# A change to a kernel

A Trainium2 kernel in raw Bass. Each change is traced through the code before it is run; then its result is given, and at the end why.

## The kernel

This version passes the check below.

~~~python
from contextlib import ExitStack
import concourse.bass as bass
from concourse import mybir
ALU = mybir.AluOpType
ACT = mybir.ActivationFunctionType
AX_X = mybir.AxisListType.X
F32 = mybir.dt.float32
I32 = mybir.dt.int32
U32 = mybir.dt.uint32
P = 128
BANK = 512
GF = 8
GS = GF // 2
T_RING = 3
SHARED_RING = 4
TURNED_RING = 6
BURST = 2
SUM_LAG = 5
LAST_SUM_LAG = 2
QUAD = 32
ORDER = ("first second",
         "turned0 cross0 turned0 cross0 first second",
         "turned0 cross1 turned1 cross0 turned0 cross1 cross1 cross0 first second",
         "cross0 turned1 cross2 turned0 cross1 turned2 cross0 turned1 turned2 cross0 turned1 turned2 first second")
PAUSE_AFTER = 4
EVAC_LEAD_0 = 2
EVAC_LEAD = 1
DVE_SHARE = {16: 7, 12: 5}
LAST_SHARE = {30: 9, 31: 11}
K_LEAD = 3
TR_STEP = (-4, -2, 4, 15)
Z_STEP = 6
MLP_STEP = {("l1", 0): (1, 11), ("l1", 1): (1, 17), ("l1", 2): (1, 21), ("l1", 3): (2, 2),
            ("l2", 0): (2, 11), ("l2", 1): (2, 18), ("l3", 0): (2, 23)}
LAST_STEP = {("l1", 0): (1, 10), ("l1", 1): (1, 13), ("l1", 2): (1, 16), ("l1", 3): (1, 18),
             ("l2", 0): (1, 21), ("l2", 1): (1, 23), ("l3", 0): (1, 26)}
def plan(fields):
    slots = []
    for h in range(fields // GF):
        f = [GF * h + x for x in range(GF)]
        n = 0
        for word in ORDER[h].split():
            if word[:-1] in ("cross", "turned"):
                kind, g, a = word[:-1], int(word[-1]), n // h
                new, old = f[2 * a:2 * a + 2], [GF * g + x for x in range(GF)]
                n += 1
                if kind == "cross":
                    slots.append(((kind, g, h, a), [[(new[x], j) for j in old] for x in (0, 1)]))
                else:
                    slots.append(((kind, g, h, a), [[(i, j) for i in old[x::2] for j in new] for x in (0, 1)]))
            elif word == "first":
                slots.append(((word, h, h, GS - 1),
                              [[(f[x], j) for j in f[2:8]] + [(f[4 + x], j) for j in f[6:8]] for x in (0, 1)]))
            else:
                slots.append(((word, h, h, GS - 1),
                              [[(f[2], j) for j in f[4:8]] + [(f[0], f[1]), (f[4], f[5])],
                               [(f[3], j) for j in f[4:8]] + [(f[3], f[2]), (f[7], f[6])]]))
    return slots
def runs(pairs):
    out = []
    for m, (i, _) in enumerate(pairs):
        if out and out[-1][0] == i:
            out[-1][2] += 1
        else:
            out.append([i, m, 1])
    return out
def z_columns(slots, dense):
    turned = [s for s, ((kind, *_), _) in enumerate(slots) if kind == "turned"]
    rest = QUAD - 2 * len(turned)
    pieces = [2 * P + QUAD * q + 2 * len(turned) + x for q in range(2 * P // QUAD) for x in range(rest)]
    dense_at, pieces = pieces[:dense], pieces[dense:]
    at, columns = 0, []
    for s, ((kind, *_), halves) in enumerate(slots):
        n = len(halves[0]) + len(halves[1])
        if kind == "turned":
            k = turned.index(s)
            columns.append([2 * P + q % 2 * P + q // 2 * QUAD + 2 * k + j for q in range(n // 2) for j in (0, 1)])
        elif n == 2 * GF and len(pieces) >= n:
            columns.append(pieces[:n])
            pieces = pieces[n:]
        else:
            columns.append(list(range(at, at + n)))
            at += n
    assert at == 2 * P and not pieces
    return columns, dense_at
def dlrm_tower(nc, dense, ids, tables, W1, b1, W2, b2, W3, KT, out):
    B, DC = dense.shape
    NF = len(tables)
    D = tables[0].shape[1]
    H1, H2 = W2.shape
    TILES = B // P
    NP = NF * (NF - 1) // 2
    GROUPS = NF // GF
    KC = W1.shape[0] // P
    M1, M2 = H1 // P, H2 // P
    SLOTS = plan(NF)
    NS = len(SLOTS)
    SIZE = [len(halves[0]) + len(halves[1]) for _, halves in SLOTS]
    K_AT = [sum(SIZE[:s]) for s in range(NS)]
    UPRIGHT = [s for s in range(NS) if SLOTS[s][0][0] != "turned"]
    TURNED = [s for s in range(NS) if SLOTS[s][0][0] == "turned"]
    Z_COLUMNS, DENSE_AT = z_columns(SLOTS, DC)
    ZB = KC - 2
    assert sum(SIZE) == NP and NP + DC == KC * P and KC == 4 and 2 * D == P and TILES % 2 == 0
    assert sorted(sum(Z_COLUMNS, DENSE_AT)) == list(range(KC * P))
    REST = QUAD - 2 * len(TURNED)
    assert len(TURNED) % BURST == 0 and DC % REST == 0
    MIXED = [n for n, s in enumerate(UPRIGHT) if Z_COLUMNS[s][0] >= ZB * P]
    LAST_MIXED = max(MIXED, default=-1)
    FIRST_BLOCK = 1 + max(n for n, s in enumerate(UPRIGHT) if Z_COLUMNS[s][0] < P)
    STEPS = TILES * NS
    first_right = [min(s for s, (k, _) in enumerate(SLOTS) if k[2] == g) for g in range(GROUPS)]
    first_own = [min(s for s, (k, _) in enumerate(SLOTS) if k[1] == k[2] == g) for g in range(GROUPS)]
    pairs = [{(min(x), max(x)) for half in halves for x in half} for _, halves in SLOTS]
    assert len(set().union(*pairs)) == NP
    last_right = [max(s for s, (k, _) in enumerate(SLOTS) if k[2] == g) for g in range(GROUPS)]
    MLPS = [(0,)] + [(2 * x - 1, 2 * x) for x in range(1, TILES // 2)] + [(TILES - 1,)]
    MLP_OF = {t: x for x, tiles in enumerate(MLPS) for t in tiles}
    upright_at = {(t, s): len(UPRIGHT) * t + n for t in range(TILES) for n, s in enumerate(UPRIGHT)}
    turned_at = {(t, s): len(TURNED) * t + n for t in range(TILES) for n, s in enumerate(TURNED)}
    bursts = len(TURNED) // BURST
    burst_at = {NS * t + TURNED[BURST * n + BURST - 1] + (LAST_SUM_LAG if t == TILES - 1 else SUM_LAG): (t, n)
                for t in range(TILES) for n in range(bursts)}
    assert len(burst_at) == TILES * bursts
    evac_at = {NS * t + TURNED[-1] + SUM_LAG: t for t in range(TILES - 1)}
    STACKS = GROUPS * GS
    UNITS = [[range(0, GS), *(range(x, x + 1) for x in range(GS, STACKS))]]
    UNITS += [[range(GS * g, GS * g + GS) for g in range(GROUPS)]] * (TILES - 1)
    def unit_of(t, stack):
        return next(n for n, unit in enumerate(UNITS[t]) if stack in unit)
    uses = []
    for n, unit in enumerate(UNITS[0]):
        g, a = unit[0] // GS, unit[0] % GS
        uses.append((first_right[g] + g * a - 1, "tr", 0, n))
    for t in range(1, TILES):
        for g in range(GROUPS):
            uses.append((NS * t + TR_STEP[g], "tr", t, g))
    for t in range(TILES - 1):
        uses.append((NS * (t + 1) + Z_STEP, "z", t, 0))
    for x, tiles in enumerate(MLPS[:-1]):
        for (what, m), at in (LAST_STEP if tiles[-1] == TILES - 2 else MLP_STEP).items():
            uses.append((NS * (tiles[-1] + at[0]) + at[1], what, x, m))
    uses.sort(key=lambda x: x[0])
    ordinal = {use[1:]: n for n, use in enumerate(uses)}
    for x, tiles in enumerate(MLPS[:-1]):
        order = [ordinal["z", t, 0] for t in tiles] + [ordinal["l1", x, m] for m in range(M1)]
        order += [ordinal["l2", x, m] for m in range(M2)] + [ordinal["l3", x, 0]]
        assert order == sorted(order) and (x == 0 or ordinal["l2", x - 1, M2 - 1] < ordinal["l1", x, 0])
    uses_at = {}
    for n, (at, *use) in enumerate(uses):
        uses_at.setdefault(at, []).append((n, *use))
    ctx = ExitStack()
    with ctx:
        def sb(name, shape, dt):
            return ctx.enter_context(nc.sbuf_tensor(name, shape, dt))
        def sem(name):
            return ctx.enter_context(nc.semaphore(name))
        kst = sb("kst", [P, NP * D // 2], F32)
        E = sb("E", [P, 2, NF, D], F32)
        eT = sb("eT", [P, 2, NF // 2, P], F32)
        prod = sb("prod", [P, SHARED_RING, 2 * BANK], F32)
        prod_t = sb("prod_t", [P, TURNED_RING, 2 * BANK], F32)
        z = sb("z", [P, 2, KC * P], F32)
        zT = sb("zT", [P, 2, KC, 2 * P], F32)
        h1T = sb("h1T", [P, M1, 2 * P], F32)
        h2T = sb("h2T", [P, M2, 2 * P], F32)
        w1 = sb("w1", [P, KC, H1], F32)
        w2 = sb("w2", [P, M1, H2], F32)
        w3 = sb("w3", [P, M2], F32)
        b1c = sb("b1c", [P, M1], F32)
        b2c = sb("b2c", [P, M2], F32)
        ident = sb("ident", [P, P], F32)
        ones = sb("ones", [P, 2 * QUAD - 2], F32)
        idx = sb("idx", [P, TILES, NF], I32)
        y = sb("y", [1, B], F32)
        pause = sb("pause", [P, BANK], F32)
        T = ctx.enter_context(nc.psum_tensor("T", [P, T_RING, 2 * BANK], F32))
        psE = ctx.enter_context(nc.psum_tensor("psE", [P, BANK], F32))
        psZ = ctx.enter_context(nc.psum_tensor("psZ", [P, BANK], F32))
        idx_first = sem("idx_first")
        idx_rest = sem("idx_rest")
        gathered_0 = [sem(f"gathered_0_{x}") for x in range(STACKS)]
        gathered = [[sem(f"gathered{u}_{g}") for g in range(GROUPS)] for u in range(2)]
        dense_in = [sem(f"dense_in{u}") for u in range(2)]
        weights_in = sem("weights_in")
        k_in = [sem(f"k_in{s}") for s in range(NS)]
        ident_0 = sem("ident_0")
        ident_1 = sem("ident_1")
        z_zero = sem("z_zero")
        ones_0 = sem("ones_0")
        ones_1 = sem("ones_1")
        paused = sem("paused")
        bank_full = sem("bank_full")
        bank_free = sem("bank_free")
        t_ready = sem("t_ready")
        mult_done = sem("mult_done")
        dve_reduced = sem("dve_reduced")
        act_reduced = sem("act_reduced")
        summed = sem("summed")
        z_block_out = sem("z_block_out")
        tail_pe = sem("tail_pe")
        tail_act = sem("tail_act")
        tail_dve = sem("tail_dve")
        y_out = sem("y_out")
        def share(t, s):
            return LAST_SHARE.get(s, DVE_SHARE[SIZE[s]]) if t == TILES - 1 else DVE_SHARE[SIZE[s]]
        ends = [T[:, (STEPS - 3 + x) % T_RING, BANK * y:BANK * y + P] for x in range(3) for y in (0, 1)]
        Z_OUT, L1_OUT = (ends[0], ends[4]), (psE[:, 0:P], ends[1], ends[2], ends[3])
        L2_OUT, L3_OUT = (ends[5], psZ[:, 0:P]), ends[0]
        LAST_ZT = (len(MLPS) - 1) % 2
        def k_cols(s):
            return slice(K_AT[s] * D // 2, (K_AT[s] + SIZE[s]) * D // 2)
        def place(t, s):
            return prod[:, upright_at[t, s] % SHARED_RING, :]
        def place_turned(t, s):
            return prod_t[:, turned_at[t, s] % TURNED_RING, :]
        def s_ring(t, s):
            return (NS * t + s) % T_RING
        block = ctx.enter_context(nc.Block())
        @block.sync
        def _(sp):
            def load_k(s):
                sp.dma_start(kst[:, k_cols(s)], KT[:, k_cols(s)]).then_inc(k_in[s], 16)
            def load_dense(t):
                to = z[:, t % 2, ZB * P:ZB * P + DC // REST * QUAD].rearrange("p (q c) -> p q c", c=QUAD)[:, :, QUAD - REST:QUAD]
                sp.dma_start(to, dense[bass.ts(t, P), :].rearrange("p (q c) -> p q c", c=REST)).then_inc(dense_in[t % 2], 16)
            def store_y(x):
                start, size = MLPS[x][0] * P, len(MLPS[x]) * P
                sp.dma_start(out[:, start:start + size], y[:, start:start + size]).then_inc(y_out, 16)
            sp.dma_start(idx[:, 0, :], ids[0:P, :]).then_inc(idx_first, 16)
            for s in range(NS):
                stack = GS * SLOTS[s][0][2] + SLOTS[s][0][3] - K_LEAD
                if SLOTS[s][0][2] > 0 and (stack < 0 or SLOTS[s][0][2:] != SLOTS[s - 1][0][2:]):
                    sp.wait_ge(gathered_0[max(0, stack)], 16 * 2)
                load_k(s)
                if s == first_own[1]:
                    sp.dma_start(idx[:, 1:TILES, :], ids[P:B, :].rearrange("(t p) f -> p t f", p=P)).then_inc(idx_rest, 16)
            sp.wait_ge(z_zero, 1)
            load_dense(0)
            load_dense(1)
            sp.wait_ge(gathered_0[STACKS - 1], 16 * 2)
            sp.dma_start(w1[:, :, :], W1.rearrange("(k p) m -> p k m", p=P)).then_inc(weights_in, 16)
            sp.dma_start(w2[:, :, :], W2.rearrange("(k p) m -> p k m", p=P)).then_inc(weights_in, 16)
            sp.dma_start(w3[:, :], W3).then_inc(weights_in, 16)
            sp.dma_start(b1c[:, :], b1).then_inc(weights_in, 16)
            sp.dma_start(b2c[:, :], b2).then_inc(weights_in, 16)
            for t in range(TILES):
                if t >= 1 and t + 1 < TILES:
                    sp.wait_ge(summed, bursts * t)
                    load_dense(t + 1)
                for x, tiles in enumerate(MLPS[:-1]):
                    if ordinal["l3", x, 0] < ordinal.get(("z", t, 0), len(uses)) and (
                            t == 0 or ordinal["l3", x, 0] >= ordinal["z", t - 1, 0]):
                        sp.wait_ge(bank_free, ordinal["l3", x, 0] + 1)
                        store_y(x)
            sp.wait_ge(tail_act, 6)
            store_y(len(MLPS) - 1)
            sp.wait_ge(y_out, 16 * len(MLPS))
        @block.gpsimd
        def _(pool):
            def gather(t, f):
                u, g = t % 2, f // GF
                if t == 0 and f == 0:
                    pool.wait_ge(idx_first, 16)
                if t == 1 and f == 0:
                    pool.wait_ge(idx_rest, 16)
                if t >= 1 and NS * (t - 1) + f > 0:
                    pool.wait_ge(mult_done, NS * (t - 1) + f)
                nc.gpsimd.indirect_dma_start(
                    out=E[:, u, f, :], out_offset=None, in_=tables[f],
                    in_offset=bass.IndirectOffsetOnAxis(ap=idx[:, t, f:f + 1].bitcast(U32), axis=0),
                ).then_inc(gathered[u][g] if t else gathered_0[f // 2], 16)
            def keep_apart(n):
                if n > 0:
                    pool.wait_ge(paused, n)
                nc.gpsimd.memset(pause[:, :], 0.0).then_inc(paused, 1)
            nc.gpsimd.memset(ident[:, :], 0.0).then_inc(ident_0, 1)
            nc.gpsimd.memset(z[:, :, ZB * P:KC * P], 0.0).then_inc(z_zero, 1)
            for f in range(GF):
                gather(0, f)
                if f % PAUSE_AFTER == PAUSE_AFTER - 1:
                    keep_apart(f // PAUSE_AFTER)
            pool.wait_ge(ident_0, 1)
            nc.gpsimd.affine_select(out=ident[:, :], in_=ident[:, :], compare_op=ALU.not_equal, fill=1.0,
                                    base=0, pattern=[[-1, P]], channel_multiplier=1).then_inc(ident_1, 1)
            for f in range(GF, NF):
                gather(0, f)
                if f % PAUSE_AFTER == PAUSE_AFTER - 1:
                    keep_apart(f // PAUSE_AFTER)
            for t in range(1, TILES):
                for f in range(NF):
                    gather(t, f)
        @block.scalar
        def _(act):
            def evacuate(n, what, x, m):
                act.wait_ge(bank_full, n + 1)
                if what == "tr":
                    unit = UNITS[x][m]
                    last = nc.scalar.activation(eT[:, x % 2, unit[0]:unit[-1] + 1, :],
                                                psE[:, 0:len(unit) * P].rearrange("p (a b) -> p a b", b=P), ACT.Copy)
                elif what == "z":
                    at = MLPS[MLP_OF[x]].index(x) * P
                    last = nc.scalar.activation(zT[:, MLP_OF[x] % 2, 0:ZB, at:at + P], psE[:, 0:ZB * P].rearrange("p (k b) -> p k b", b=P), ACT.Copy)
                else:
                    size = len(MLPS[x]) * P
                    if what == "l1":
                        last = nc.scalar.activation(h1T[:, m, 0:size], psE[:, 0:size], ACT.Relu, bias=b1c[:, m:m + 1])
                    elif what == "l2":
                        last = nc.scalar.activation(h2T[:, m, 0:size], psE[:, 0:size], ACT.Relu, bias=b2c[:, m:m + 1])
                    else:
                        last = nc.scalar.activation(y[:, MLPS[x][0] * P:MLPS[x][0] * P + size], psE[0:1, 0:size], ACT.Copy)
                last.then_inc(bank_free, 1)
            def evacuate_block(t):
                at = MLPS[MLP_OF[t]].index(t) * P
                act.wait_ge(summed, bursts * (t + 1))
                nc.scalar.activation(zT[:, MLP_OF[t] % 2, ZB:KC, at:at + P], psZ[:, 0:2 * P].rearrange("p (k b) -> p k b", b=P), ACT.Copy).then_inc(z_block_out, 1)
            def reduce(t, s):
                act.wait_ge(mult_done, NS * t + s + 1)
                if t == 0 and s == UPRIGHT[0]:
                    act.wait_ge(z_zero, 1)
                if s == UPRIGHT[0] and t >= 2:
                    act.wait_ge(bank_full, ordinal["z", t - 2, 0] + 1)
                    act.wait_ge(summed, bursts * (t - 1))
                for m in range(share(t, s), SIZE[s]):
                    x = place(t, s)[:, m * D:(m + 1) * D]
                    last = nc.scalar.activation(x, x, ACT.Copy, accum_out=z[:, t % 2, Z_COLUMNS[s][m]:Z_COLUMNS[s][m] + 1])
                last.then_inc(act_reduced, 1)
            evacs_at = {}
            for at, some in uses_at.items():
                lead = EVAC_LEAD_0 if at < NS else EVAC_LEAD
                evacs_at.setdefault(max(-1, at - lead), []).extend(some)
            first_layer = True
            for n, *use in evacs_at.get(-1, []):
                evacuate(n, *use)
            for t in range(TILES):
                for s in range(NS):
                    if NS * t + s in evac_at:
                        evacuate_block(evac_at[NS * t + s])
                    for n, what, x, m in evacs_at.get(NS * t + s, []):
                        if what == "l1" and first_layer:
                            act.wait_ge(weights_in, 5 * 16)
                            first_layer = False
                        evacuate(n, what, x, m)
                    if (t, s) in upright_at:
                        reduce(t, s)
                    if (t, s) == (TILES - 1, NS - 3):
                        act.wait_ge(tail_pe, 1)
                        nc.scalar.activation(zT[:, LAST_ZT, 0, 0:P], Z_OUT[0], ACT.Copy).then_inc(tail_act, 1)
                        evacuate_block(TILES - 1)
            act.wait_ge(tail_pe, 2)
            nc.scalar.activation(zT[:, LAST_ZT, 1, 0:P], Z_OUT[1], ACT.Copy).then_inc(tail_act, 1)
            for m in (0, 2):
                act.wait_ge(tail_pe, 3 + m)
                nc.scalar.activation(h1T[:, m, 0:P], L1_OUT[m], ACT.Relu, bias=b1c[:, m:m + 1]).then_inc(tail_act, 1)
            act.wait_ge(tail_pe, 3 + M1)
            nc.scalar.activation(h2T[:, 0, 0:P], L2_OUT[0], ACT.Relu, bias=b2c[:, 0:1]).then_inc(tail_act, 1)
            act.wait_ge(tail_pe, 3 + M1 + M2)
            nc.scalar.activation(y[:, B - P:B], L3_OUT[0:1], ACT.Copy).then_inc(tail_act, 1)
        @block.vector
        def _(dve):
            def multiply(t, s):
                (kind, g, h, a), _ = SLOTS[s]
                u = t % 2
                dve.wait_ge(t_ready, NS * t + s + 1)
                if kind == "turned":
                    if t == 0 or s == first_right[h] or SLOTS[s - 1][0][0] != "turned":
                        dve.wait_ge(bank_free, ordinal["tr", t, unit_of(t, GS * h + a)] + 1)
                    n = turned_at[t, s] - TURNED_RING
                    if n >= 0:
                        dve.wait_ge(summed, n // BURST + 1)
                    j = (GF * h) // 2 + a
                    nc.vector.tensor_tensor(place_turned(t, s).rearrange("p (q b) -> p q b", b=P),
                                            T[:, s_ring(t, s), :].rearrange("p (q b) -> p q b", b=P),
                                            eT[:, u, j:j + 1, :].broadcast_to([P, 2 * GS, P]), ALU.mult).then_inc(mult_done, 1)
                    return
                if s == first_own[h]:
                    if t == 0:
                        for x in range(GS * h, GS * h + GS):
                            dve.wait_ge(gathered_0[x], 16 * 2)
                    else:
                        dve.wait_ge(gathered[u][h], 16 * GF * ((t + 1) // 2))
                before = upright_at[t, s] - SHARED_RING + 1
                if before > 0:
                    dve.wait_ge(act_reduced, before)
                    dve.wait_ge(dve_reduced, before)
                p = place(t, s)[:, 0:SIZE[s] * D].rearrange("p (x m h) -> p x m h", x=2, h=D)
                ts = T[:, s_ring(t, s), :].rearrange("p (x m h) -> p x m h", x=2, h=D)
                right = E[:, u, GF * g:GF * g + GF, :]
                def twice(a, c):
                    return right[:, a:c, :].unsqueeze(1).broadcast_to([P, 2, c - a, D])
                if kind == "cross":
                    last = nc.vector.tensor_tensor(p, ts, twice(0, GF), ALU.mult)
                elif kind == "first":
                    nc.vector.tensor_tensor(p[:, :, 0:6, :], ts[:, :, 0:6, :], twice(2, 8), ALU.mult)
                    last = nc.vector.tensor_tensor(p[:, :, 6:8, :], ts[:, :, 6:8, :], twice(6, 8), ALU.mult)
                else:
                    nc.vector.tensor_tensor(p[:, :, 0:4, :], ts[:, :, 0:4, :], twice(4, 8), ALU.mult)
                    last = nc.vector.tensor_tensor(p[:, :, 4:6, :], ts[:, :, 4:6, :],
                                                   right.rearrange("p (k f) h -> p f k h", k=2)[:, 1:3, :, :], ALU.mult)
                last.then_inc(mult_done, 1)
            def reduce(t, s):
                k, at = share(t, s), Z_COLUMNS[s][0]
                assert Z_COLUMNS[s][:k] == list(range(at, at + k))
                dve.wait_ge(mult_done, NS * t + s + 1)
                nc.vector.tensor_reduce(z[:, t % 2, at:at + k], place(t, s)[:, 0:k * D].rearrange("p (n h) -> p n h", h=D),
                                        AX_X, ALU.add).then_inc(dve_reduced, 1)
            nc.vector.memset(ones[:, :], 0.0).then_inc(ones_0, 1)
            dve.wait_ge(ones_0, 1)
            for x in (0, 1):
                nc.vector.memset(ones[x * D:x * D + D, QUAD - 2 + x:QUAD - 1 + x], 1.0).then_inc(ones_1, 1)
            for at in range(STEPS + 1):
                t, s = at // NS, at % NS
                if at < STEPS:
                    multiply(t, s)
                    if t == 0 and s == UPRIGHT[0]:
                        dve.wait_ge(z_zero, 1)
                    if s == UPRIGHT[0] and t >= 2:
                        dve.wait_ge(bank_full, ordinal["z", t - 2, 0] + 1)
                        dve.wait_ge(summed, bursts * (t - 1))
                if at >= 1 and ((at - 1) // NS, (at - 1) % NS) in upright_at:
                    reduce((at - 1) // NS, (at - 1) % NS)
            def relu(o, x, bias):
                nc.vector.tensor_scalar(o, x, bias, 0.0, ALU.add, ALU.max).then_inc(tail_dve, 1)
            for m in (1, 3):
                dve.wait_ge(tail_pe, 3 + m)
                relu(h1T[:, m, 0:P], L1_OUT[m], b1c[:, m:m + 1])
            dve.wait_ge(tail_pe, 4 + M1)
            relu(h2T[:, 1, 0:P], L2_OUT[1], b2c[:, 1:2])
        @block.tensor
        def _(pe):
            def transpose_unit(t, n):
                unit = UNITS[t][n]
                if t > 0:
                    pe.wait_ge(gathered[t % 2][n], 16 * GF * ((t + 1) // 2))
                for at, x in enumerate(unit):
                    f = 2 * x
                    if t == 0:
                        pe.wait_ge(gathered_0[x], 16 * 2)
                    last = nc.tensor.transpose(psE[:, at * P:(at + 1) * P], E[:, t % 2, f:f + 2, :].rearrange("p f h -> p (f h)"), ident[:, :])
                last.then_inc(bank_full, 1)
            def transpose_z(t):
                pe.wait_ge(dve_reduced, len(UPRIGHT) * (t + 1))
                pe.wait_ge(act_reduced, len(UPRIGHT) * (t + 1))
                for k in range(ZB):
                    last = nc.tensor.transpose(psE[:, k * P:(k + 1) * P], z[:, t % 2, k * P:(k + 1) * P], ident[:, :])
                return last
            def layer(o, w, src, blocks, part):
                for k in range(blocks)[part]:
                    last = nc.tensor.matmul(o, w(k), src[:, k, :], start=(k == 0), stop=(k == blocks - 1))
                return last
            def dense_layer(what, x, m, size, o, part=slice(None)):
                if what == "l1":
                    return layer(o, lambda k: w1[:, k, m * P:(m + 1) * P], zT[:, x % 2, :, 0:size], KC, part)
                if what == "l2":
                    return layer(o, lambda k: w2[:, k, m * P:(m + 1) * P], h1T[:, :, 0:size], M1, part)
                return layer(o[0:1], lambda k: w3[:, k:k + 1], h2T[:, :, 0:size], M2, part)
            def wait_inputs(what, x, m):
                if what == "l1" and m == 0:
                    if x == 0:
                        pe.wait_ge(weights_in, 5 * 16)
                    pe.wait_ge(z_block_out, MLPS[x][-1] + 1)
            def use_bank(n, what, x, m):
                if n > 0:
                    pe.wait_ge(bank_free, n)
                if what == "tr":
                    transpose_unit(x, m)
                elif what == "z":
                    transpose_z(x).then_inc(bank_full, 1)
                else:
                    wait_inputs(what, x, m)
                    size = len(MLPS[x]) * P
                    dense_layer(what, x, m, size, psE[:, 0:size]).then_inc(bank_full, 1)
            def products(t, s):
                (kind, g, h, a), halves = SLOTS[s]
                if t == 0:
                    pe.wait_ge(k_in[s], 16)
                if t == 0 or s == first_right[h]:
                    pe.wait_ge(bank_free, ordinal["tr", t, unit_of(t, GS * h + a)] + 1)
                if NS * t + s >= T_RING:
                    pe.wait_ge(mult_done, NS * t + s - T_RING + 1)
                at = K_AT[s] * D // 2
                if kind == "turned":
                    for m in range(GS):
                        for x in (0, 1):
                            rows = slice(x * D, x * D + D)
                            last = nc.tensor.matmul(T[:, s_ring(t, s), x * BANK + m * P:x * BANK + (m + 1) * P],
                                                    kst[rows, at + m * P:at + (m + 1) * P], eT[rows, t % 2, GS * g + m, :],
                                                    start=True, stop=True)
                    last.then_inc(t_ready, 1)
                    return
                parts = [runs(half) for half in halves]
                order = [(x, *part) for both in zip(*parts) for x, part in enumerate(both)]
                order += [(x, *part) for x in (0, 1) for part in parts[x][min(map(len, parts)):]]
                for x, i, m, w in order:
                    rows = slice(x * D, x * D + D)
                    assert i % 2 == x
                    last = nc.tensor.matmul(T[:, s_ring(t, s), x * BANK + m * D:x * BANK + (m + w) * D],
                                            eT[rows, t % 2, i // 2, :], kst[rows, at + m * D:at + (m + w) * D], start=True, stop=True)
                last.then_inc(t_ready, 1)
            def sum_burst(t, n):
                pe.wait_ge(mult_done, NS * t + TURNED[BURST * n + BURST - 1] + 1)
                if n == 0 and t == 0:
                    pe.wait_ge(ones_1, 2)
                if n == 0 and t > 0:
                    pe.wait_ge(z_block_out, t)
                if n == 0:
                    pe.wait_ge(dve_reduced, len(UPRIGHT) * t + LAST_MIXED + 1)
                    pe.wait_ge(act_reduced, len(UPRIGHT) * t + LAST_MIXED + 1)
                    pe.wait_ge(dense_in[t % 2], 16 * (t // 2 + 1))
                    for k in (0, 1):
                        nc.tensor.matmul(psZ[:, k * P:(k + 1) * P], z[:, t % 2, (ZB + k) * P:(ZB + k + 1) * P], ident[:, :],
                                         is_transpose=True, start=(k == 0), stop=False)
                for k in range(BURST * n, BURST * n + BURST):
                    p = place_turned(t, TURNED[k])
                    for c in range(P // QUAD):
                        last = nc.tensor.matmul(psZ[c * QUAD:(c + 1) * QUAD, 0:2 * P], ones[:, QUAD - 2 - 2 * k:2 * QUAD - 2 - 2 * k],
                                                p[:, 2 * c * P:(2 * c + 2) * P], start=False, stop=(k == len(TURNED) - 1))
                last.then_inc(summed, 1)
            pe.wait_ge(ident_1, 1)
            for n, *use in uses_at.get(-1, []):
                use_bank(n, *use)
            for at in range(STEPS):
                products(at // NS, at % NS)
                for n, *use in uses_at.get(at, []):
                    use_bank(n, *use)
                if at in burst_at and at < STEPS - 1:
                    sum_burst(*burst_at[at])
            def transpose_last(k, slots):
                pe.wait_ge(dve_reduced, len(UPRIGHT) * (TILES - 1) + slots)
                pe.wait_ge(act_reduced, len(UPRIGHT) * (TILES - 1) + slots)
                nc.tensor.transpose(Z_OUT[k], z[:, (TILES - 1) % 2, k * P:(k + 1) * P], ident[:, :]).then_inc(tail_pe, 1)
            def last_l1(m, k):
                return nc.tensor.matmul(L1_OUT[m], w1[:, k, m * P:(m + 1) * P], zT[:, LAST_ZT, k, 0:P], start=(k == 2), stop=(k == 1))
            pe.wait_ge(mult_done, STEPS - 2)
            transpose_last(0, FIRST_BLOCK)
            for at in range(STEPS - 1, STEPS + LAST_SUM_LAG):
                if at in burst_at:
                    sum_burst(*burst_at[at])
            pe.wait_ge(bank_free, len(uses))
            pe.wait_ge(z_block_out, TILES)
            for m in range(M1):
                if m == 2:
                    pe.wait_ge(mult_done, STEPS - 1)
                for k in (2, 3):
                    last_l1(m, k)
            pe.wait_ge(tail_act, 1)
            for m in range(M1):
                last_l1(m, 0)
            pe.wait_ge(mult_done, STEPS)
            transpose_last(1, len(UPRIGHT))
            pe.wait_ge(tail_act, 2)
            for m in range(M1):
                last_l1(m, 1).then_inc(tail_pe, 1)
            for k in range(M1):
                if k % 2:
                    pe.wait_ge(tail_dve, k // 2 + 1)
                else:
                    pe.wait_ge(tail_act, 3 + k // 2)
                for m in range(M2):
                    last = nc.tensor.matmul(L2_OUT[m], w2[:, k, m * P:(m + 1) * P], h1T[:, k, 0:P], start=(k == 0), stop=(k == M1 - 1))
                    if k == M1 - 1:
                        last.then_inc(tail_pe, 1)
            for k in range(M2):
                if k:
                    pe.wait_ge(tail_dve, 3)
                else:
                    pe.wait_ge(tail_act, 5)
                last = nc.tensor.matmul(L3_OUT[0:1], w3[:, k:k + 1], h2T[:, k, 0:P], start=(k == 0), stop=(k == M2 - 1))
            last.then_inc(tail_pe, 1)
def kernel(**inputs):
    import numpy as np
    import concourse.bacc as bacc
    from concourse.bass_utils import run_bass_kernel_spmd
    nc = bacc.Bacc("TRN2", target_bir_lowering=False, num_devices=1)
    arrays = {}
    def given(name, a):
        a = np.ascontiguousarray(a)
        arrays[name] = a
        return nc.dram_tensor(name, a.shape, mybir.dt.from_np(a.dtype), kind="ExternalInput").ap()
    fields = inputs["ids"].shape[1]
    args = [given(n, inputs[n]) for n in ("dense_ctx", "ids")]
    args.append([given(f"tbl_{f}", inputs[f"tbl_{f}"]) for f in range(fields)])
    def number(i, j):
        i, j = min(i, j), max(i, j)
        return i * (fields - 1) - i * (i - 1) // 2 + j - i - 1
    slots = plan(fields)
    W1 = np.asarray(inputs["W_top1"])
    pairs = W1.shape[0] - inputs["dense_ctx"].shape[1]
    columns, dense_at = z_columns(slots, W1.shape[0] - pairs)
    W1z = np.empty_like(W1)
    for s, (_, halves) in enumerate(slots):
        W1z[columns[s]] = W1[[number(i, j) for i, j in halves[0] + halves[1]]]
    W1z[dense_at] = W1[pairs:]
    args += [given("W_top1", W1z), given("b_top1", np.asarray(inputs["b_top1"]).reshape(-1, P).T),
             given("W_top2", inputs["W_top2"]), given("b_top2", np.asarray(inputs["b_top2"]).reshape(-1, P).T),
             given("W_top3", np.asarray(inputs["W_top3"]).reshape(-1, P).T)]
    k = np.asarray(inputs["L0_rec_kernel"])
    rows = [np.concatenate([k[:, number(i, j), :].T if i < j else k[:, number(i, j), :]
                            for _, halves in slots for i, j in halves[x]], axis=1) for x in (0, 1)]
    args.append(given("K_T", np.concatenate(rows, axis=0)))
    batch = inputs["ids"].shape[0]
    out = nc.dram_tensor("y_out_dram", (1, batch), F32, kind="ExternalOutput").ap()
    dlrm_tower(nc, *args, out)
    r = run_bass_kernel_spmd(nc, [arrays], core_ids=[0])
    return r.results[0]["y_out_dram"].reshape(batch, 1)
~~~

## The check

Each version is built for the chip and then run in the instruction-level simulator with its race detector on. The run must end, and the outputs must be finite and agree with the reference within bounds. A version can fail by a data race, a semaphore race, a deadlock, NaN or inf, wrong values, a read of memory that it has not written, or a refusal by the build. The simulator fills memory that was never written with NaN and refuses most reads of bytes that still belong to an earlier tile.

## Change 1, to the kernel above

~~~diff
--- before.py
+++ after.py
@@ -12,9 +12,9 @@
 GF = 8
 GS = GF // 2
 T_RING = 3
-SHARED_RING = 4
-TURNED_RING = 6
-BURST = 2
+SHARED_RING = 6
+TURNED_RING = 8
+BURST = 4
 SUM_LAG = 5
 LAST_SUM_LAG = 2
 QUAD = 32
@@ -25,9 +25,10 @@
 PAUSE_AFTER = 4
 EVAC_LEAD_0 = 2
 EVAC_LEAD = 1
-DVE_SHARE = {16: 7, 12: 5}
+DVE_SHARE = {"cross": 7, "first": 7, "second": 7}
 LAST_SHARE = {30: 9, 31: 11}
 K_LEAD = 3
+MIXED_CROSS = (0, 1, 3)
 TR_STEP = (-4, -2, 4, 15)
 Z_STEP = 6
 MLP_STEP = {("l1", 0): (1, 11), ("l1", 1): (1, 17), ("l1", 2): (1, 21), ("l1", 3): (2, 2),
@@ -49,13 +50,16 @@
                 else:
                     slots.append(((kind, g, h, a), [[(i, j) for i in old[x::2] for j in new] for x in (0, 1)]))
             elif word == "first":
-                slots.append(((word, h, h, GS - 1),
-                              [[(f[x], j) for j in f[2:8]] + [(f[4 + x], j) for j in f[6:8]] for x in (0, 1)]))
+                slots.append(((word, h, h, GS - 1), [[(i, j) for i in (f[x], f[x + 2]) for j in f[4:8]] for x in (0, 1)]))
             else:
                 slots.append(((word, h, h, GS - 1),
-                              [[(f[2], j) for j in f[4:8]] + [(f[0], f[1]), (f[4], f[5])],
-                               [(f[3], j) for j in f[4:8]] + [(f[3], f[2]), (f[7], f[6])]]))
+                              [[(f[i + 4 * k], f[j + 4 * k]) for k in (0, 1) for i, j in ((2, 1), (0, 2), (0, 3))],
+                               [(f[i + 4 * k], f[j + 4 * k]) for k in (0, 1) for i, j in ((1, 0), (3, 1), (3, 2))]]))
     return slots
+def bank_of(kind, x):
+    return 1 - x if kind == "second" else x
+def placed(kind, halves):
+    return halves[1] + halves[0] if kind == "second" else halves[0] + halves[1]
 def runs(pairs):
     out = []
     for m, (i, _) in enumerate(pairs):
@@ -69,13 +73,15 @@
     rest = QUAD - 2 * len(turned)
     pieces = [2 * P + QUAD * q + 2 * len(turned) + x for q in range(2 * P // QUAD) for x in range(rest)]
     dense_at, pieces = pieces[:dense], pieces[dense:]
+    cross = [s for s, ((kind, *_), _) in enumerate(slots) if kind == "cross"]
+    mixed = [cross[n] for n in MIXED_CROSS]
     at, columns = 0, []
     for s, ((kind, *_), halves) in enumerate(slots):
         n = len(halves[0]) + len(halves[1])
         if kind == "turned":
             k = turned.index(s)
             columns.append([2 * P + q % 2 * P + q // 2 * QUAD + 2 * k + j for q in range(n // 2) for j in (0, 1)])
-        elif n == 2 * GF and len(pieces) >= n:
+        elif s in mixed:
             columns.append(pieces[:n])
             pieces = pieces[n:]
         else:
@@ -104,7 +110,7 @@
     assert sum(SIZE) == NP and NP + DC == KC * P and KC == 4 and 2 * D == P and TILES % 2 == 0
     assert sorted(sum(Z_COLUMNS, DENSE_AT)) == list(range(KC * P))
     REST = QUAD - 2 * len(TURNED)
-    assert len(TURNED) % BURST == 0 and DC % REST == 0
+    assert len(TURNED) % BURST == 0 and DC % REST == 0 and len(UPRIGHT) % 2 == 0 and SHARED_RING % 2 == 0
     MIXED = [n for n, s in enumerate(UPRIGHT) if Z_COLUMNS[s][0] >= ZB * P]
     LAST_MIXED = max(MIXED, default=-1)
     FIRST_BLOCK = 1 + max(n for n, s in enumerate(UPRIGHT) if Z_COLUMNS[s][0] < P)
@@ -116,6 +122,11 @@
     last_right = [max(s for s, (k, _) in enumerate(SLOTS) if k[2] == g) for g in range(GROUPS)]
     MLPS = [(0,)] + [(2 * x - 1, 2 * x) for x in range(1, TILES // 2)] + [(TILES - 1,)]
     MLP_OF = {t: x for x, tiles in enumerate(MLPS) for t in tiles}
+    REDUCES = [[tuple(UPRIGHT[n:n + 2]) for n in range(0, len(UPRIGHT), 2)] for t in range(TILES)]
+    REDUCES[-1][-1:] = [(s,) for s in UPRIGHT[-2:]]
+    def reduces_of(n):
+        t, n = divmod(n, len(UPRIGHT))
+        return sum(map(len, REDUCES[:t])) + sum(UPRIGHT.index(some[0]) < n for some in (REDUCES[t] if t < TILES else []))
     upright_at = {(t, s): len(UPRIGHT) * t + n for t in range(TILES) for n, s in enumerate(UPRIGHT)}
     turned_at = {(t, s): len(TURNED) * t + n for t in range(TILES) for n, s in enumerate(TURNED)}
     bursts = len(TURNED) // BURST
@@ -172,7 +183,7 @@
         ident = sb("ident", [P, P], F32)
         ones = sb("ones", [P, 2 * QUAD - 2], F32)
         idx = sb("idx", [P, TILES, NF], I32)
-        y = sb("y", [1, B], F32)
+        y = sb("y", [1, 2, 2 * P], F32)
         pause = sb("pause", [P, BANK], F32)
         T = ctx.enter_context(nc.psum_tensor("T", [P, T_RING, 2 * BANK], F32))
         psE = ctx.enter_context(nc.psum_tensor("psE", [P, BANK], F32))
@@ -203,7 +214,7 @@
         tail_dve = sem("tail_dve")
         y_out = sem("y_out")
         def share(t, s):
-            return LAST_SHARE.get(s, DVE_SHARE[SIZE[s]]) if t == TILES - 1 else DVE_SHARE[SIZE[s]]
+            return LAST_SHARE.get(s, DVE_SHARE[SLOTS[s][0][0]]) if t == TILES - 1 else DVE_SHARE[SLOTS[s][0][0]]
         ends = [T[:, (STEPS - 3 + x) % T_RING, BANK * y:BANK * y + P] for x in range(3) for y in (0, 1)]
         Z_OUT, L1_OUT = (ends[0], ends[4]), (psE[:, 0:P], ends[1], ends[2], ends[3])
         L2_OUT, L3_OUT = (ends[5], psZ[:, 0:P]), ends[0]
@@ -226,7 +237,7 @@
                 sp.dma_start(to, dense[bass.ts(t, P), :].rearrange("p (q c) -> p q c", c=REST)).then_inc(dense_in[t % 2], 16)
             def store_y(x):
                 start, size = MLPS[x][0] * P, len(MLPS[x]) * P
-                sp.dma_start(out[:, start:start + size], y[:, start:start + size]).then_inc(y_out, 16)
+                sp.dma_start(out[:, start:start + size], y[:, x % 2, 0:size]).then_inc(y_out, 16)
             sp.dma_start(idx[:, 0, :], ids[0:P, :]).then_inc(idx_first, 16)
             for s in range(NS):
                 stack = GS * SLOTS[s][0][2] + SLOTS[s][0][3] - K_LEAD
@@ -308,7 +319,9 @@
                     elif what == "l2":
                         last = nc.scalar.activation(h2T[:, m, 0:size], psE[:, 0:size], ACT.Relu, bias=b2c[:, m:m + 1])
                     else:
-                        last = nc.scalar.activation(y[:, MLPS[x][0] * P:MLPS[x][0] * P + size], psE[0:1, 0:size], ACT.Copy)
+                        if x >= 2:
+                            act.wait_ge(y_out, 16 * (x - 1))
+                        last = nc.scalar.activation(y[:, x % 2, 0:size], psE[0:1, 0:size], ACT.Copy)
                 last.then_inc(bank_free, 1)
             def evacuate_block(t):
                 at = MLPS[MLP_OF[t]].index(t) * P
@@ -355,7 +368,8 @@
             act.wait_ge(tail_pe, 3 + M1)
             nc.scalar.activation(h2T[:, 0, 0:P], L2_OUT[0], ACT.Relu, bias=b2c[:, 0:1]).then_inc(tail_act, 1)
             act.wait_ge(tail_pe, 3 + M1 + M2)
-            nc.scalar.activation(y[:, B - P:B], L3_OUT[0:1], ACT.Copy).then_inc(tail_act, 1)
+            act.wait_ge(y_out, 16 * (len(MLPS) - 2))
+            nc.scalar.activation(y[:, LAST_ZT, 0:P], L3_OUT[0:1], ACT.Copy).then_inc(tail_act, 1)
         @block.vector
         def _(dve):
             def multiply(t, s):
@@ -382,28 +396,31 @@
                 before = upright_at[t, s] - SHARED_RING + 1
                 if before > 0:
                     dve.wait_ge(act_reduced, before)
-                    dve.wait_ge(dve_reduced, before)
+                    dve.wait_ge(dve_reduced, reduces_of(before))
                 p = place(t, s)[:, 0:SIZE[s] * D].rearrange("p (x m h) -> p x m h", x=2, h=D)
                 ts = T[:, s_ring(t, s), :].rearrange("p (x m h) -> p x m h", x=2, h=D)
                 right = E[:, u, GF * g:GF * g + GF, :]
-                def twice(a, c):
-                    return right[:, a:c, :].unsqueeze(1).broadcast_to([P, 2, c - a, D])
                 if kind == "cross":
-                    last = nc.vector.tensor_tensor(p, ts, twice(0, GF), ALU.mult)
+                    last = nc.vector.tensor_tensor(p, ts, right.unsqueeze(1).broadcast_to([P, 2, GF, D]), ALU.mult)
                 elif kind == "first":
-                    nc.vector.tensor_tensor(p[:, :, 0:6, :], ts[:, :, 0:6, :], twice(2, 8), ALU.mult)
-                    last = nc.vector.tensor_tensor(p[:, :, 6:8, :], ts[:, :, 6:8, :], twice(6, 8), ALU.mult)
+                    rights = right[:, 4:8, :].rearrange("p f h -> p (f h)").unsqueeze(1).broadcast_to([P, 4, 4 * D])
+                    last = nc.vector.tensor_tensor(place(t, s).rearrange("p (k m) -> p k m", k=4),
+                                                   T[:, s_ring(t, s), :].rearrange("p (k m) -> p k m", k=4), rights, ALU.mult)
                 else:
-                    nc.vector.tensor_tensor(p[:, :, 0:4, :], ts[:, :, 0:4, :], twice(4, 8), ALU.mult)
-                    last = nc.vector.tensor_tensor(p[:, :, 4:6, :], ts[:, :, 4:6, :],
-                                                   right.rearrange("p (k f) h -> p f k h", k=2)[:, 1:3, :, :], ALU.mult)
+                    rights = bass.AP(right.tensor, right.offset, [list(right.ap[0]), [D, 2], [4 * D, 2], [1, 3 * D]])
+                    last = nc.vector.tensor_tensor(p.rearrange("p x (k m) h -> p x k (m h)", k=2),
+                                                   ts[:, :, 0:6, :].rearrange("p x (k m) h -> p x k (m h)", k=2), rights, ALU.mult)
                 last.then_inc(mult_done, 1)
-            def reduce(t, s):
-                k, at = share(t, s), Z_COLUMNS[s][0]
-                assert Z_COLUMNS[s][:k] == list(range(at, at + k))
-                dve.wait_ge(mult_done, NS * t + s + 1)
-                nc.vector.tensor_reduce(z[:, t % 2, at:at + k], place(t, s)[:, 0:k * D].rearrange("p (n h) -> p n h", h=D),
-                                        AX_X, ALU.add).then_inc(dve_reduced, 1)
+            def reduce(t, some):
+                k, at = share(t, some[0]), Z_COLUMNS[some[0]][0]
+                by = Z_COLUMNS[some[-1]][0] - at if len(some) > 1 else P
+                for n, s in enumerate(some):
+                    assert share(t, s) == k and Z_COLUMNS[s][:k] == list(range(at + n * by, at + n * by + k))
+                dve.wait_ge(mult_done, NS * t + some[-1] + 1)
+                ring = upright_at[t, some[0]] % SHARED_RING
+                p = prod[:, ring:ring + len(some), 0:k * D].rearrange("p x (n h) -> p x n h", h=D)
+                to = z[:, t % 2, at:at + k]
+                nc.vector.tensor_reduce(bass.AP(to.tensor, to.offset, [list(to.ap[0]), [by, len(some)], [1, k]]), p, AX_X, ALU.add).then_inc(dve_reduced, 1)
             nc.vector.memset(ones[:, :], 0.0).then_inc(ones_0, 1)
             dve.wait_ge(ones_0, 1)
             for x in (0, 1):
@@ -417,8 +434,10 @@
                     if s == UPRIGHT[0] and t >= 2:
                         dve.wait_ge(bank_full, ordinal["z", t - 2, 0] + 1)
                         dve.wait_ge(summed, bursts * (t - 1))
-                if at >= 1 and ((at - 1) // NS, (at - 1) % NS) in upright_at:
-                    reduce((at - 1) // NS, (at - 1) % NS)
+                t, s = (at - 1) // NS, (at - 1) % NS
+                for some in REDUCES[t] if at >= 1 else []:
+                    if some[-1] == s:
+                        reduce(t, some)
             def relu(o, x, bias):
                 nc.vector.tensor_scalar(o, x, bias, 0.0, ALU.add, ALU.max).then_inc(tail_dve, 1)
             for m in (1, 3):
@@ -439,7 +458,7 @@
                     last = nc.tensor.transpose(psE[:, at * P:(at + 1) * P], E[:, t % 2, f:f + 2, :].rearrange("p f h -> p (f h)"), ident[:, :])
                 last.then_inc(bank_full, 1)
             def transpose_z(t):
-                pe.wait_ge(dve_reduced, len(UPRIGHT) * (t + 1))
+                pe.wait_ge(dve_reduced, reduces_of(len(UPRIGHT) * (t + 1)))
                 pe.wait_ge(act_reduced, len(UPRIGHT) * (t + 1))
                 for k in range(ZB):
                     last = nc.tensor.transpose(psE[:, k * P:(k + 1) * P], z[:, t % 2, k * P:(k + 1) * P], ident[:, :])
@@ -494,7 +513,8 @@
                 for x, i, m, w in order:
                     rows = slice(x * D, x * D + D)
                     assert i % 2 == x
-                    last = nc.tensor.matmul(T[:, s_ring(t, s), x * BANK + m * D:x * BANK + (m + w) * D],
+                    bank = bank_of(kind, x) * BANK
+                    last = nc.tensor.matmul(T[:, s_ring(t, s), bank + m * D:bank + (m + w) * D],
                                             eT[rows, t % 2, i // 2, :], kst[rows, at + m * D:at + (m + w) * D], start=True, stop=True)
                 last.then_inc(t_ready, 1)
             def sum_burst(t, n):
@@ -504,7 +524,7 @@
                 if n == 0 and t > 0:
                     pe.wait_ge(z_block_out, t)
                 if n == 0:
-                    pe.wait_ge(dve_reduced, len(UPRIGHT) * t + LAST_MIXED + 1)
+                    pe.wait_ge(dve_reduced, reduces_of(len(UPRIGHT) * t + LAST_MIXED + 1))
                     pe.wait_ge(act_reduced, len(UPRIGHT) * t + LAST_MIXED + 1)
                     pe.wait_ge(dense_in[t % 2], 16 * (t // 2 + 1))
                     for k in (0, 1):
@@ -526,7 +546,7 @@
                 if at in burst_at and at < STEPS - 1:
                     sum_burst(*burst_at[at])
             def transpose_last(k, slots):
-                pe.wait_ge(dve_reduced, len(UPRIGHT) * (TILES - 1) + slots)
+                pe.wait_ge(dve_reduced, reduces_of(len(UPRIGHT) * (TILES - 1) + slots))
                 pe.wait_ge(act_reduced, len(UPRIGHT) * (TILES - 1) + slots)
                 nc.tensor.transpose(Z_OUT[k], z[:, (TILES - 1) % 2, k * P:(k + 1) * P], ident[:, :]).then_inc(tail_pe, 1)
             def last_l1(m, k):
@@ -588,8 +608,8 @@
     pairs = W1.shape[0] - inputs["dense_ctx"].shape[1]
     columns, dense_at = z_columns(slots, W1.shape[0] - pairs)
     W1z = np.empty_like(W1)
-    for s, (_, halves) in enumerate(slots):
-        W1z[columns[s]] = W1[[number(i, j) for i, j in halves[0] + halves[1]]]
+    for s, ((kind, *_), halves) in enumerate(slots):
+        W1z[columns[s]] = W1[[number(i, j) for i, j in placed(kind, halves)]]
     W1z[dense_at] = W1[pairs:]
     args += [given("W_top1", W1z), given("b_top1", np.asarray(inputs["b_top1"]).reshape(-1, P).T),
              given("W_top2", inputs["W_top2"]), given("b_top2", np.asarray(inputs["b_top2"]).reshape(-1, P).T),
~~~

### Trace

1. Hunks in order.
 - Constants: `SHARED_RING` 4→6, `TURNED_RING` 6→8, `BURST` 2→4; `DVE_SHARE` keyed by kind; `MIXED_CROSS` added.
 - `plan`: new pair lists for "first" and "second"; `bank_of`, `placed` added.
 - `z_columns`: mixed slots now named by `MIXED_CROSS`.
 - `REDUCES`, `reduces_of`: one DVE reduce per two upright slots, so `dve_reduced` counts differ.
 - `y` becomes `[1, 2, 2 * P]`; `store_y` and two ACT writes use it; ACT gains waits on `y_out`.
 - DVE `multiply` ("first", "second") and `reduce`: new access patterns over `T`, `E`, `prod`, `z`.
 - PE: `bank_of` in `products`; converted `dve_reduced` waits. Host: `placed` for W1.

2. Shapes. `ORDER` has four groups, so NF=32, D=64, NP=496, DC=16, NS=32. Turned slots: 2,4,8,10,12,19,21,23,25,26,28,29 (12). Cross: 3,5,9,11,13,14,15,18,20,22,24,27 (12). First: 0,6,16,30. Second: 1,7,17,31. Upright: 20. Bursts per tile: 12/4=3.

3. Are the pairs complete? "first" gives {0..3}×{4..7}, 16 pairs. "second" gives 6 pairs in each half of the group, 12. The total is 28 = 8·7/2. Even `i` is in half 0 and odd in half 1, so `assert i % 2 == x` holds.

4. Columns. REST=32-24=8, so there are 64 pieces; 16 go to dense, 48 to slots 3, 5 and 11. The rest take 4·16+4·12+9·16=256, and `at == 2 * P and not pieces` holds. Slot 16 starts at 120, slot 17 at 136, slot 18 at 148.

5. Do the "second" products meet the right fields? Bank 0 holds half 1, with j = 0,1,2 and 4,5,6. The pattern `[D, 2], [4 * D, 2], [1, 3 * D]` starts bank 0 at field 0 and bank 1 at field 1, giving 0,1,2/4,5,6 and 1,2,3/5,6,7. Half 0 has j = 1,2,3/5,6,7. They match; `prod` then holds half 1 before half 0, as `placed` states. The two row tiles still write different banks, which the Trainium skill's PSUM page requires. Three free dims per operand, as the old "cross" had.

6. "first": four chunks of 256 floats, each f[x] or f[x+2] against fields 4..7, with the right operand broadcast four times. Correct.

7. Paired reduce. Pairs: (0,1),(3,5),(6,7),(9,11),(13,14),(15,16),(17,18),(20,22),(24,27),(30,31). For (3,5): at=344, by=64, second run 408..414, which is slot 5's first seven. For (9,11): 56 and 472. All shares are 7, except on the last tile, where 30 and 31 are single with 9 and 11. The ring start is even modulo 6, so it never wraps. The wait on `mult_done` for `some[-1]` covers both slots. ACT writes floats 448 and up of each row, DVE reads 0..447: disjoint bytes.

8. Could the ring of 6 be overwritten early? Upright n replaces n-6; `before`=n-5. `reduces_of(n-5)` counts reduces whose first index is at most n-6, thus the one that contains n-6. For n=6: before=1, one reduce, pair (0,1), issued at slot 2; upright 6 is slot 9. The DVE queue has it earlier, so no self-wait.

9. Bursts. Turned k=8 (slot 25) overwrites k=0 and waits `summed` for burst 0, issued at PE step 10+5=15. Next tile's k=4 (slot 12) needs burst 2, issued at 29+5=34, the next tile's step 2. On the last tile bursts fall at 12, 25 and 31; the last one is taken after the loop. Burst 0 at step 12 needs `reduces_of` of index 8, four reduces; the pair (9,11) is issued after multiply 12, whose products precede the burst. ACT's slot 11 reduce precedes only evacuations up to step 13, and PE runs its step 12 uses before the burst. No cycle.

10. Tail. FIRST_BLOCK=12 (slot 16 at index 11), so six reduces, the last (15,16). `reduces_of(20*TILES)` takes all of them, including the singles. The z transposes likewise.

11. Space: `prod` and `prod_t` grow 8 KiB each to 24 and 32 KiB. The sum without `idx` is about 189,000 bytes plus 128 per tile, well below 208 KiB for ordinary batches.

12. `y` reuse. Earlier each store had its own columns and `y_out` was waited on only at its total. Now ACT for x>=2 runs `act.wait_ge(y_out, 16 * (x - 1))` before writing `y[:, x % 2, 0:size]`, meant to show that store x-2 has read its half. At x=2 the value is 16, meant as store 0. Which stores can have incremented by then?

13. SP issues store 0 after `bank_free` reaches l3 of 0, and store 1 after l3 of 1. Between them SP waits only on `bank_free` and `summed`; it waits on `y_out` only at the very end. ACT has evacuated l3 of 1 before it reaches l3 of 2, so store 1 may be in flight at the wait. Both add to the one semaphore. The Trainium skill's DMA page says that a DMA's engines post separately, that completion is not FIFO per issuing engine, and that two DMAs in flight on one semaphore can satisfy a wait meant for the first.

14. Does any other edge order store 0's completion before store 1's issue? `bank_free`, `summed` and `dense_in` carry nothing from `y_out`. No line closes it. The same holds at the tail: `act.wait_ge(y_out, 16 * (len(MLPS) - 2))` while store len-2 may also be in flight. With 4 tiles this is a wait for 16 with stores 0 and 1 both outstanding. Only 2 tiles would make it harmless (value 0), and the batch is not printed. Other DMA semaphores avoid this: `gathered` and `dense_in` are split by parity, `k_in` by slot, and `weights_in` is waited on at its total.

15. Weighing. Pair algebra, columns, paired reduces, rings and bursts close. The unclosed place is the shared `y_out`: a partial-count wait that increments of two unordered stores can meet. In time the stores lie two tiles apart, so values would likely be right, but an ordering check does not rest on time. The forecast is a semaphore race on `y_out`; the overwrite of `y` behind it would be the data race that follows. The risk to this forecast is a detector that counts stores of one queue as ordered.

Verdict before the run: it fails with a semaphore race (chance of passing: 22 in 100).

### Result

The version failed with a semaphore race.

~~~text
SemaphoreRace: Activation (I-3590) waits for semaphore $178 y_out >= 16, which can be met by SP (I-112) (incremented it to 16) and also by SP (I-118) (incremented it to 32): on hardware the wait may pass after either.
~~~

## Trying a fix

Steps 12 to 14 found this fault: the Activation wait `y_out >= 16` is meant for store 0, SP's I-112, while store 1, I-118, likewise increments it without an ordering edge. Each half of `y` needs its own semaphore, at both ACT waits and SP's final wait.

~~~diff
--- before.py
+++ after.py
@@ -213,5 +213,5 @@
         tail_act = sem("tail_act")
         tail_dve = sem("tail_dve")
-        y_out = sem("y_out")
+        y_out = [sem(f"y_out{u}") for u in range(2)]
         def share(t, s):
             return LAST_SHARE.get(s, DVE_SHARE[SLOTS[s][0][0]]) if t == TILES - 1 else DVE_SHARE[SLOTS[s][0][0]]
@@ -238,5 +238,5 @@
             def store_y(x):
                 start, size = MLPS[x][0] * P, len(MLPS[x]) * P
-                sp.dma_start(out[:, start:start + size], y[:, x % 2, 0:size]).then_inc(y_out, 16)
+                sp.dma_start(out[:, start:start + size], y[:, x % 2, 0:size]).then_inc(y_out[x % 2], 16)
             sp.dma_start(idx[:, 0, :], ids[0:P, :]).then_inc(idx_first, 16)
             for s in range(NS):
@@ -267,5 +267,6 @@
             sp.wait_ge(tail_act, 6)
             store_y(len(MLPS) - 1)
-            sp.wait_ge(y_out, 16 * len(MLPS))
+            for u in range(2):
+                sp.wait_ge(y_out[u], 16 * len(MLPS[u::2]))
         @block.gpsimd
         def _(pool):
@@ -321,5 +322,5 @@
                     else:
                         if x >= 2:
-                            act.wait_ge(y_out, 16 * (x - 1))
+                            act.wait_ge(y_out[x % 2], 16 * (x // 2))
                         last = nc.scalar.activation(y[:, x % 2, 0:size], psE[0:1, 0:size], ACT.Copy)
                 last.then_inc(bank_free, 1)
@@ -369,5 +370,5 @@
             nc.scalar.activation(h2T[:, 0, 0:P], L2_OUT[0], ACT.Relu, bias=b2c[:, 0:1]).then_inc(tail_act, 1)
             act.wait_ge(tail_pe, 3 + M1 + M2)
-            act.wait_ge(y_out, 16 * (len(MLPS) - 2))
+            act.wait_ge(y_out[LAST_ZT], 16 * ((len(MLPS) - 1) // 2))
             nc.scalar.activation(y[:, LAST_ZT, 0:P], L3_OUT[0:1], ACT.Copy).then_inc(tail_act, 1)
         @block.vector
~~~

Before store x, exactly x // 2 stores have used its half. Store x is issued only after ACT has waited for them, through `bank_free` or `tail_act`, so no later increment can meet the wait. SP issues store x-2 without needing l3 of x, so no cycle arises. One semaphore is added. The remaining risk is a fault in the paired reduces or new products that the race hid; steps 3 to 10 make that unlikely. Chance of passing: 90 in 100.

The patched version passed the check.

The pass bears the forecast out: with one semaphore for each half of `y`, a later store of the other half cannot fill the count. The patch cures the fault and keeps the rotation, both ACT waits and the rest of the change; it gives up no overlap, and SP's end wait still covers every store. No hunk was tested alone, so the tail's wait is not proven separately, and the patched version was not run on a chip.

## Why change 1 failed

The deciding rule is in the Trainium skill's DMA page: two DMAs in flight on one semaphore can fill a count meant for the first. Before the change each store had its own columns of `y`, and `y_out` was waited on only at its total. A chip could therefore overwrite a half still being read, though the gap between stores likely makes that rare (not run).

The trace in hindsight. The forecast was right, and steps 12 to 14 decided it. The counts of slots, columns, paired reduces, rings, bursts and bytes hold on recount, and the patched version's pass agrees with them. One bound in step 9 is wrong: on the last tile `EVAC_LEAD` is 1, so the evacuations ahead of ACT's slot 11 reduce reach only step 12. Step 13 would have closed a cycle, since PE issues that use after the burst at step 12; the conclusion of no cycle stands.

Step 15 is false for the last two pairs: "the stores lie two tiles apart". Stores 0 and 1 are 64 slots apart when there are more than 4 tiles, but `LAST_STEP` puts the last store of the loop 32+3=35 slots after the one before it, and the tail's store follows that one after only the last few slots and the closing layers.

The doubt whether the detector counts these two stores of one queue as ordered is settled for this wait: it does not order their increments of `y_out`. Step 14 left the batch open, as it is not printed.

To carry over. When a buffer that was written once becomes a rotating one, check each new wait on a partial count of a DMA semaphore. Every store whose increment the wait does not count must be ordered after that wait, or after the increments that the wait counts.
